# A change to a kernel

A Trainium2 kernel in raw Bass. Each change is traced through the code before it is run; then its result is given, and at the end why.

## The inputs

From the reference program:

~~~python
kernel_name = 'mk_adj_resnorm_d2_adj_r2_372e08'
_drawn_inputs = setup_inputs
def setup_inputs(seed: int=0):
    np.random.seed(seed)
    _w = jnp.asarray
    def _rec_inputs():
        import jax
        import jax.numpy as jnp
        _gk = jax.random.key(seed)
        x = -0.0004776 + 1.001 * jax.random.normal(jax.random.fold_in(_gk, 1), (1354, 512), jnp.float32)
        _a = jax.random.bernoulli(jax.random.fold_in(_gk, 2), 0.0118168, (1354, 1354))
        _a = jnp.logical_or(_a, jnp.eye(1354, dtype=bool))
        _af = _a.astype(jnp.float32)
        adj = _af
        return (x, adj)
    x, adj = _rec_inputs()
    def _L0_gnn_setup():
        import jax, jax.numpy as jnp
        import numpy as np
        N, H, E, HEADS = (1500, 512, 10000, 8)
        DK = H // HEADS
        key = jax.random.key(seed)
        k1, k2, k3, k4 = jax.random.split(key, 4)
        inst_feature = jax.random.normal(k1, (N, H), dtype=jnp.float32)
        rel_pair_index = jax.random.randint(k2, (E, 2), 0, N, dtype=jnp.int64)
        agg = jnp.zeros((N, N), dtype=jnp.float32)
        agg = agg.at[rel_pair_index[:, 0], rel_pair_index[:, 1]].set(1.0)
        agg = agg.at[jnp.arange(N), jnp.arange(N)].set(1.0)
        std = float(np.sqrt(2.0 / (H + DK)))
        Wq = jax.random.normal(k3, (H, H), dtype=jnp.float32) * std
        Wk = jax.random.normal(k4, (H, H), dtype=jnp.float32) * std
        bq = jnp.zeros((H,), dtype=jnp.float32)
        bk = jnp.zeros((H,), dtype=jnp.float32)
        return {'inst_feature': inst_feature, 'aggregator_matrix': agg, 'rel_pair_index': rel_pair_index, 'Wq': Wq, 'bq': bq, 'Wk': Wk, 'bk': bk}
    _L0_gnn_all = _L0_gnn_setup()
    _L0_gnn_in = {k: v for k, v in _L0_gnn_all.items() if k in ('rel_pair_index', 'Wq', 'bq', 'Wk', 'bk')}
    del _L0_gnn_all
    def _L1_gnn_setup():
        import jax, jax.numpy as jnp
        import numpy as np
        N = 4096
        D = 512
        def adjacent_mat(adj):
            adj = adj + jnp.eye(adj.shape[0], dtype=adj.dtype)
            deg = jnp.sum(adj, axis=1)
            dinv = jnp.where(deg > 0, deg ** (-0.5), 0.0).astype(adj.dtype)
            return dinv[:, None] * adj * dinv[None, :]
        key = jax.random.key(seed)
        k1, k2 = jax.random.split(key)
        x = jax.random.normal(k1, (N, D), dtype=jnp.float32)
        Coefficient2 = 1e-08 * jnp.ones((N, N), dtype=jnp.float32)
        A = jax.random.uniform(k2, (N, N), dtype=jnp.float32)
        return {'x': x, 'Coefficient2': Coefficient2, 'A': A}
    _L1_gnn_all = _L1_gnn_setup()
    _L1_gnn_in = {k: v for k, v in _L1_gnn_all.items() if k in ()}
    del _L1_gnn_all
    return {'x': x, 'adj': adj, 'L0_gnn_rel_pair_index': _L0_gnn_in['rel_pair_index'], 'L0_gnn_Wq': _L0_gnn_in['Wq'], 'L0_gnn_bq': _L0_gnn_in['bq'], 'L0_gnn_Wk': _L0_gnn_in['Wk'], 'L0_gnn_bk': _L0_gnn_in['bk']}
def setup_inputs(seed=0):
    import zlib
    import numpy as np
    out = dict(_drawn_inputs(seed))
    spreads = {'L0_gnn_bq': (0.0, 0.8), 'L0_gnn_bk': (0.0, 0.8)}
    factors = {'L0_gnn_Wq': 4.81, 'L0_gnn_Wk': 4.595}
    for name, (base, spread) in spreads.items():
        noise = np.random.default_rng([zlib.crc32(name.encode()), seed]).standard_normal(out[name].shape)
        drawn = base * np.exp(spread * noise) if base else spread * noise
        out[name] = jnp.asarray(drawn.astype(out[name].dtype))
    for name, factor in factors.items():
        out[name] = (out[name] * factor).astype(out[name].dtype)
    return out
~~~

## The kernel

This version passes the check below. Parts that the changes do not touch are left out, as marked.

~~~python
import concourse.bass as bass
from concourse import mybir
from concourse.alu_op_type import AluOpType as ALU
from contextlib import ExitStack
import numpy as np
ACT = mybir.ActivationFunctionType
AX = mybir.AxisListType
f32, bf16, f16, i32 = mybir.dt.float32, mybir.dt.bfloat16, mybir.dt.float16, mybir.dt.int32
P = 128
N, H = 1354, 512
HEADS = 8
DK = H // HEADS
E = 10000
C = -(-N // P)
NP = C * P
TAIL = N - (C - 1) * P
EC = -(-E // P)
EFULL = E // EC
EREST = E - EFULL * EC
HC = H // P
# ... lines 21 to 23 left out
E_ZERO = float(np.exp(-DIAG))
FAR = 1e30
XS, ZS = 2048.0, 64.0
EXPONENT = 0x7F800000
# ... lines 28 to 35 stand in the diff
EX_S, EX_0, EX_D, EX_ONE, EX_FIRST, EX_N = 0, HEADS, 2 * HEADS, 3 * HEADS, 3 * HEADS + 1, 3 * HEADS + 2
class Steps:
    def __init__(self, eng, sem, base=0, by=1):
        self.eng, self.sem, self.base, self.by, self.n = eng, sem, base, by, 0
    def __call__(self, instruction):
# ... lines 41 to 47 stand in the diff
        ctx.enter_context(nc.allow_non_contiguous_dma(reason="the adjacency's diagonal"))
        def sb(name, shape, dt):
            return ctx.enter_context(nc.sbuf_tensor(name, shape, dt))
        def sem(name):
            return ctx.enter_context(nc.semaphore(name))
        at = sb("at", [P, C, NP], f16)
        bm = sb("bm", [P, C, NP], f16)
        xs = sb("xs", [P, C, H], f32)
# ... lines 56 to 58 left out
        gath = sb("gath", [P, 2, H], f32)
        gath_u = sb("gath_u", [P, HU], f32)
        gath_t = sb("gath_t", [P, 2, HC, P], f32)
        biases = sb("biases", [1, 2, H], f32)
        slot_cols = sb("slot_cols", [P, P, ECP], f16)
        xt = work[:, 0:2 * C * H].rearrange("p (s c d) -> p s c d", s=2, c=C)
        onehot = work[:, 0:ECP * P].rearrange("p (s c) -> p s c", c=ECP)
        words = work[:, :].bitcast(f32)
        rows_e = words[:, ECP * P // 2:ECP * P // 2 + NP]
        diag = words[:, 0:10 * P].rearrange("p (h s) -> p h s", h=10)
        far = words[:, 10 * P:18 * P].rearrange("p (h s) -> p h s", h=HEADS)
        prod = words[:, 18 * P:18 * P + H]
        k_sb = words[:, 18 * P + H:18 * P + 2 * H]
        zt = u[:, :, :].rearrange("p c d -> p (c d)")[:, 0:C * H].bitcast(f16).rearrange("p (s c d) -> p s c d", s=2, c=C)
        stg = stage[:, :].rearrange("p (s n) -> p s n", s=STAGES)
        w_sb = stage[:, 0:2 * HC * H].rearrange("p (w c n) -> p w c n", w=2, c=HC)
        ident = sb("ident", [P, P], f32)
        ident16 = sb("ident16", [P, P], f16)
# ... lines 77 to 89 left out
        code = sb("code", [P, EC, 3], f16)
# ... lines 91 to 97 left out
        slots = sb("slots", [P, EC, 5], f32)
        scores = sb("scores", [P, EC, HEADS], f32)
        exps = sb("exps", [P, EC, EX_N], f32)
        so = sb("so", [P, 5], f32)
        so_i = sb("so_i", [P, 2], i32)
        other = sb("other", [P, 2], f32)
        ahead = sb("ahead", [P, 1], f32)
        earlier = sb("earlier", [P, 4], f32)
# ... lines 106 to 109 left out
        s8 = sb("s8", [P, HEADS], f32)
# ... lines 111 to 120 left out
        coef = sb("coef", [P, 4], f32)
        one_z = sb("one_z", [P, C], f32)
        one_c = sb("one_c", [P, C], f32)
        one_x = sb("one_x", [P, C], f32)
        a_ii = sb("a_ii", [P, C], f32)
        row3 = sb("row3", [P, C, 3], f32)
        row_a = sb("row_a", [P, C], f32)
        deg = sb("deg", [P, C], f32)
# ... lines 129 to 147 stand in the diff
        stage_in = [sem(f"stage_in{i}") for i in range(STAGES)]
        at_even = sem("at_even")
# ... lines 150 to 155 left out
        peak_found = sem("peak_found")
# ... lines 157 to 160 left out
        x_hi = sem("x_hi")
        x_lo = sem("x_lo")
# ... lines 163 to 169 stand in the diff
        v_step = sem("v_step")
        v_passed = sem("v_passed")
# ... lines 172 to 175 left out
        u_stored = sem("u_stored")
# ... lines 177 to 185 stand in the diff
        l1_turned_sb = sem("l1_turned_sb")
# ... lines 187 to 189 left out
        l1_tile = sem("l1_tile")
# ... lines 191 to 196 left out
        l2_arg = sem("l2_arg")
# ... lines 198 to 204 stand in the diff
        l3_sum = sem("l3_sum")
# ... lines 206 to 217 stand in the diff
        bx_done = sem("bx_done")
# ... lines 219 to 224 stand in the diff
        std1 = sem("std1")
        scaled = sem("scaled")
        out_done = sem("out_done")
        x_rows = x[0:(C - 1) * P, :].rearrange("(c p) d -> p c d", p=P)
# ... lines 229 to 234 left out
        def _(sp):
            sp.wait_ge(pads, 1)
            sp.dma_start(raw[0:EFULL, :, :], pairs[0:EFULL * EC, :].rearrange("(p c) two -> p c two", c=EC)).then_inc(pairs_in, 16)
# ... lines 238 to 245 stand in the diff
                    sp.wait_ge(at_odd if j % 2 else at_even, j // 2 + 1)
                rows = P if k < C - 1 else TAIL
                sp.dma_start(stg[0:rows, k % STAGES, 0:N], adj_t[k * P:k * P + rows, :]).then_inc(stage_in[k % STAGES], 16)
            sp.dma_start(a_ii[:, 0:C - 1].rearrange("p (c o) -> p c o", o=1), bass.AP(tensor=adj_t.tensor, offset=0, ap=[[N + 1, P], [P * (N + 1), C - 1], [1, 1]])).then_inc(aii_in, 16)
            sp.dma_start(a_ii[0:TAIL, C - 1:C],
                         bass.AP(tensor=adj_t.tensor, offset=(C - 1) * P * (N + 1), ap=[[N + 1, TAIL], [1, 1]])).then_inc(aii_in, 16)
            sp.dma_start(biases[0:1, 0, :], bq.rearrange("(o n) -> o n", o=1)).then_inc(bias_in, 16)
            sp.dma_start(biases[0:1, 1, :], bk.rearrange("(o n) -> o n", o=1)).then_inc(bias_in, 16)
            sp.wait_ge(at_even, (C + 1) // 2)
# ... lines 255 to 268 left out
        def _(pool):
# ... lines 270 to 282 left out
            pool.iota(slot_id[:, :], pattern=[[P, EC]], base=0, channel_multiplier=1, **imp).then_inc(consts, 1)
# ... lines 284 to 286 left out
            for c in range(EC):
                pool.indirect_dma_start(out=kept[:, c:c + 1], out_offset=None, in_=adj_flat,
                                        in_offset=bass.IndirectOffsetOnAxis(ap=at_idx[:, c:c + 1], axis=0)).then_inc(kept_in, 16)
            def pool_wait(signal, value):
# ... lines 291 to 313 stand in the diff
            act.wait_ge(scale_ready, 1)
            for k in range(C):
                act.activation(xt[:, 0, k, :], xs[:, k, :], ACT.Copy, scale=scale[:, 0:1]).then_inc(x_hi, 1)
                if k % 2 == 0:
# ... lines 318 to 321 left out
                    act.activation(at[0:rows, k, 0:N], stg[0:rows, k % STAGES, 0:N], ACT.Copy).then_inc(at_even, 1)
            def ax_evacuate(i, bank):
                act.wait_ge(ax_done, i + 1)
                act.activation(u[:, i, 0:H], ps[:, bank, :], ACT.Copy, scale=scale[:, 1:2]).then_inc(ax_out, 1)
            def adj_rows(r):
                for n, (lo, hi) in enumerate(PIECES):
# ... lines 328 to 346 stand in the diff
                    act.wait_ge(l1_turned, 2 * t + w + 1)
                    act.activation(gath_t[:, 1 - w, :, :], ps[:, 4 - w, :].rearrange("p (c s) -> p c s", c=HC),
                                   ACT.Copy).then_inc(l1_turned_sb, 1)
                act.wait_ge(l1_k, t + 1)
                act.activation(k_sb, ps[:, 6, :], ACT.Copy).then_inc(l1_k_sb, 1)
# ... lines 352 to 364 stand in the diff
                               scale=dinv_z[:, i:i + 1]).then_inc(zt_hi, 1)
            for i in range(C):
                act.wait_ge(var1, i + 1)
                act.activation(std[:, i:i + 1], mv[:, i, 1:2], ACT.Sqrt, bias=eps_c[:, 0:1]).then_inc(std1, 1)
        @block.tensor
        def _(pe):
            def together(bank_free, ready, matrix, terms, done):
                def k_step(k, first, last):
                    ready(k)
                    for i in GROUP_A:
                        if first:
                            bank_free(i)
                        for s in range(2):
                            m = pe.matmul(ps[:, i, :], matrix[:, k, i * P:(i + 1) * P], terms[:, s, k, :],
                                          start=first and s == 0, stop=last and s == 1)
                        if last:
                            m.then_inc(done, 1)
                k_step(0, True, False)
# ... lines 383 to 399 stand in the diff
            pe.wait_ge(pads, 7)
            pe.wait_ge(scale_found, 1)
            pe.matmul(ps[:, 7, P:P + 2], ones[0:1, :], peak_i[0:1, 2:4].bitcast(f32), start=True, stop=True).then_inc(scale_row, 1)
            for k in range(C):
                pe.wait_ge(x_lo, k + 1)
                pe.wait_ge(at_odd if k % 2 else at_even, k // 2 + 1)
                for i in GROUP_A:
                    for s in range(2):
                        m = pe.matmul(ps[:, i, :], at[:, k, i * P:(i + 1) * P], xt[:, s, k, :],
# ... lines 409 to 428 stand in the diff
            tiles = loop_tiles(pe)
# ... lines 430 to 444 stand in the diff
                    for c in range(HC):
                        m = pe.matmul(ps[:, 5 + w, :], gath_t[:, w, c, :], w_sb[:, w, c, :], start=False, stop=(c == HC - 1))
                    m.then_inc(done, 1)
                pe.wait_ge(l1_tile, t + 1)
            with pe.Fori(0, tiles) as t:
                with pe.Fori(0, tiles) as o:
                    pe.wait_ge(id_diag, t * tiles + o + 1)
                    pe.matmul(ps[:, 7, 0:2 * P], ones[:, :], words[:, 8 * P:10 * P], start=True, stop=True).then_inc(id_row, 1)
                    pe.wait_ge(s_diag, t * tiles + o + 1)
# ... lines 454 to 477 stand in the diff
            dve.memset(raw[:, :, :], N).then_inc(pads, 1)
            dve.memset(xs[:, C - 1, :], 0.0).then_inc(pads, 1)
            dve.memset(a_ii[:, :], 0.0).then_inc(pads, 1)
            dve.memset(eps_c[:, :], EPS).then_inc(pads, 1)
            dve.memset(at[:, C - 1, :], 0.0).then_inc(pads, 1)
# ... lines 483 to 488 stand in the diff
            dve.wait_ge(pairs_in, 32)
            main(dve.tensor_copy(pf[:, :, :], raw[:, :, :]))
            main(dve.tensor_scalar(pg[:, :, :], pf[:, :, :], 0.0, float(N), ALU.is_lt, ALU.mult))
            main(dve.tensor_tensor(pf[:, :, :], pf[:, :, :], pg[:, :, :], ALU.add))
# ... lines 493 to 497 left out
            main(dve.scalar_tensor_tensor(ok2[:, :], pf[:, :, 1], float(N), pf[:, :, 0], ALU.mult, ALU.add))
            dve.tensor_tensor(at_idx[:, :], ok2[:, :], ok[:, :], ALU.mult).then_inc(idx_ready, 1)
# ... lines 500 to 511 stand in the diff
            dve.wait_ge(scale_row, 1)
            dve.tensor_copy(scale[:, :], ps[:, 7, P:P + 2]).then_inc(scale_ready, 1)
            dve.wait_ge(scale_ready, 1)
            for k in range(C):
                if k % 2:
                    dve.wait_ge(stage_in[k % STAGES], 16 * (k // STAGES + 1))
                    dve.tensor_copy(at[:, k, 0:N], stg[:, k % STAGES, 0:N]).then_inc(at_odd, 1)
                dve.wait_ge(x_hi, k + 1)
                dve.scalar_tensor_tensor(xt[:, 1, k, :], xs[:, k, :], scale[:, 0:1], xt[:, 0, k, :],
                                         ALU.mult, ALU.subtract).then_inc(x_lo, 1)
# ... lines 522 to 528 stand in the diff
                                              ALU.mult, ALU.add))
            main(dve.tensor_reduce(row_a[:, :], row3[:, :, :], AX.X, ALU.add))
            dve.wait_ge(aii_in, 32)
            dve.tensor_scalar(deg[:, :], deg[:, :], 0.5, 1.0, ALU.mult, ALU.add).then_inc(deg_ready, 1)
            main(dve.tensor_tensor(row_a[:, :], row_a[:, :], a_ii[:, :], ALU.subtract))
            main(dve.tensor_copy(u[:, :, H], row_a[:, :]))
            dve.tensor_copy(u[:, :, H + 1], a_ii[:, :]).then_inc(counts_ready, 1)
            main(dve.tensor_scalar(one_c[:, :], row_a[:, :], E_ZERO, 1.0, ALU.mult, ALU.add))
            main(dve.reciprocal(one_z[:, :], one_c[:, :]))
# ... lines 538 to 553 stand in the diff
            dve.tensor_copy(total16[:, :], rank[:, EC - 1:EC]).then_inc(base_in, 1)
            dve.wait_ge(base_done, 1)
            main(dve.tensor_copy(base[:, :], ps[:, 5, 0:2]))
            main(dve.scalar_tensor_tensor(rank[:, :], rank[:, :], base[:, 0:1], ok[:, :], ALU.add, ALU.mult))
            main(dve.tensor_scalar(count_i[:, 0:1], base[:, 1:2], 1.0, float(P - 1), ALU.max, ALU.add))
            dve.tensor_scalar(tiles_i[:, :], count_i[:, 0:1], 7, None, ALU.logical_shift_right).then_inc(tiles_ready, 1)
            tiles = loop_tiles(dve)
            def held(t, table):
                return table[:, bass.ds(t, 1), :].rearrange("p o f -> p (o f)")
            def spread(columns, n):
# ... lines 564 to 590 stand in the diff
                dve.tensor_copy(s8[:, :], held(t, scores)).then_inc(l2_step, 1)
# ... lines 592 to 595 left out
                dve.sem_inc(v_passed, 1)
                with dve.Fori(0, tiles) as o:
# ... lines 598 to 611 left out
                    dve.scalar_tensor_tensor(same_row[:, :], slot_col[:, :], ahead[:, :], same_row[:, :], ALU.is_lt, ALU.mult,
                                             accum_out=earlier[:, 2:3]).then_inc(row_step, 1)
                    one.n += 1
                    one(dve.scalar_tensor_tensor(same_key[:, :], slot_col[:, :], ahead[:, :], same_key[:, :], ALU.is_lt, ALU.mult,
                                                 accum_out=earlier[:, 3:4]))
# ... lines 617 to 625 left out
                dve.tensor_tensor(ex[:, EX_S:EX_S + HEADS], s8[:, :], m8[:, :], ALU.subtract).then_inc(l2_step, 1)
# ... lines 627 to 629 left out
                dve.sem_inc(l2_arg, 1)
                step(dve.tensor_scalar(ex[:, EX_ONE:EX_ONE + 1], earlier[:, 1:2], 0.0, so[:, USED:USED + 1], ALU.is_equal, ALU.mult))
                step(dve.tensor_scalar(ex[:, EX_FIRST:EX_FIRST + 1], earlier[:, 0:1], 0.0, so[:, USED:USED + 1], ALU.is_equal, ALU.mult))
                dve.wait_ge(l2_exp, t + 1)
                step(dve.tensor_scalar(ex[:, EX_S:EX_S + HEADS], ex[:, EX_S:EX_S + HEADS], ex[:, EX_ONE:EX_ONE + 1], None, ALU.mult))
# ... lines 635 to 643 stand in the diff
                step.n += 2
                step(dve.tensor_copy(ex[:, :], held(t, exps)))
                dve.wait_ge(l3_row, t + 1)
                dve.sem_inc(v_passed, 1)
                with dve.Fori(0, tiles) as o:
                    turn = t * tiles + o
                    one = Steps(dve, sum_step, turn * SUM_STEPS)
                    dve.tensor_copy(ex_other[:, :], held(o, exps)).then_inc(sum_step, 1)
# ... lines 652 to 672 left out
                dve.scalar_tensor_tensor(coef[:, 1:2], wcd[:, 1:2], ex[:, EX_ONE:EX_ONE + 1], wcd[:, 0:1], ALU.mult, ALU.subtract).then_inc(l3_step, 1)
                dve.tensor_scalar(coef[:, 2:3], wcd[:, 1:2], alone[:, 2:3], ex[:, EX_FIRST:EX_FIRST + 1], ALU.subtract, ALU.mult).then_inc(l3_step, 1)
                step.n += 2
                step(dve.tensor_scalar(coef[:, 3:4], wcd[:, 2:3], alone[:, 1:2], ex[:, EX_FIRST:EX_FIRST + 1], ALU.subtract, ALU.mult))
                step(dve.scalar_tensor_tensor(coef[:, 3:4], coef[:, 2:3], gath_u[:, H + 1:H + 2], coef[:, 3:4], ALU.mult, ALU.subtract))
                dve.wait_ge(l3_obj, 16 * t + 16)
# ... lines 679 to 712 stand in the diff
                                             zt[:, 0, i, :], ALU.mult, ALU.subtract)
                m.then_inc(zt_lo, 1)
                if i in GROUP_B:
                    dve.wait_ge(zt_lo, i + 1)
                    dve.sem_inc(late_free, 1)
            for i in range(C):
                dve.wait_ge(y_done, i + 1)
                dve.scalar_tensor_tensor(xs[:, i, :], ps[:, i if i in GROUP_A else 6 + (i + 1) % 2, :], 1.0 / ZS, xs[:, i, :],
                                         ALU.mult, ALU.add).then_inc(y_added, 1)
# ... lines 722 to 749 left out
~~~

## The check

Each version is built for the chip and then run in the instruction-level simulator with its race detector on. The run must end, and the outputs must be finite and agree with the reference within bounds. A version can fail by a data race, a semaphore race, a deadlock, NaN or inf, wrong values, a read of memory that it has not written, or a refusal by the build. The simulator fills memory that was never written with NaN and refuses most reads of bytes that still belong to an earlier tile.

## Change 1, to the kernel above

~~~diff
--- before.py
+++ after.py
@@ -28,8 +28,8 @@
 TOP = 127 + 14 + 127
 GROUP_A = list(range(0, 6))
 GROUP_B = list(range(6, C))
+HALF = 6
 PIECES = [(0, 4), (4, 8), (8, C)]
-BATCHES = [[0], [1, 2], [3, 4, 5], list(range(6, C))]
 ECP = EC + EC % 2
 HU = H + 2
 SUB, OBJ, USED, SUB1, KEY = range(5)
@@ -41,7 +41,7 @@
         instruction.then_inc(self.sem, self.by)
         self.n += self.by
         self.eng.wait_ge(self.sem, self.base + self.n)
-LOOP1_STEPS, LOOP2_STEPS, ROW_STEPS, LOOP3_STEPS, SUM_STEPS = 10, 12, 12, 20, 3
+PACK_STEPS, SCORE_STEPS, LOOP2_STEPS, ROW_STEPS, LOOP3_STEPS, SUM_STEPS = 5, 3, 12, 12, 20, 3
 def build(nc, x, adj_t, pairs, wq_t, bq, wk_t, bk, out):
     ctx = ExitStack()
     with ctx:
@@ -129,19 +129,21 @@
         dinv = sb("dinv", [P, C], f32)
         dinv_x = sb("dinv_x", [P, C], f32)
         dinv_z = sb("dinv_z", [P, C], f32)
-        peak = sb("peak", [P, 2], f32)
+        peak = sb("peak", [P, 4], f32)
         peak_i = sb("peak_i", [1, 4], i32)
         scale = sb("scale", [P, 2], f32)
         stats = sb("stats", [P, C, 6], f32)
         mv = sb("mv", [P, C, 2], f32)
         std = sb("std", [P, C], f32)
         rstd = sb("rstd", [P, C], f32)
+        nmr = sb("nmr", [P, C], f32)
+        warm = sb("warm", [P, 1], f32)
         eps_c = sb("eps_c", [P, 1], f32)
         ps = ctx.enter_context(nc.psum_tensor("ps", [P, 8, 512], f32))
         u_rows = nc.dram_tensor("u_rows", [N, HU], f32).ap()
         pads = sem("pads")
         pairs_in = sem("pairs_in")
-        x_in = sem("x_in")
+        x_in = [sem("x_in0"), sem("x_in1")]
         aii_in = sem("aii_in")
         bias_in = sem("bias_in")
         w_in = sem("w_in")
@@ -163,7 +165,7 @@
         ax_done = sem("ax_done")
         ax_out = sem("ax_out")
         a_piece = sem("a_piece")
-        a_out = sem("a_out")
+        piece_free = sem("piece_free")
         bm_ready = sem("bm_ready")
         deg_ready = sem("deg_ready")
         root_ready = sem("root_ready")
@@ -177,9 +179,11 @@
         one_ready = sem("one_ready")
         x_scaled = sem("x_scaled")
         l1_step = sem("l1_step")
+        score_step = sem("score_step")
         l1_onehot = sem("l1_onehot")
         l1_packed = sem("l1_packed")
-        l1_idx = sem("l1_idx")
+        l1_slots = sem("l1_slots")
+        idx_taken = sem("idx_taken")
         l1_sub = sem("l1_sub")
         l1_obj = sem("l1_obj")
         l1_turned = sem("l1_turned")
@@ -198,7 +202,6 @@
         l2_exp = sem("l2_exp")
         l3_step = sem("l3_step")
         sum_step = sem("sum_step")
-        l3_idx = sem("l3_idx")
         l3_diag = sem("l3_diag")
         l3_row = sem("l3_row")
         l3_same = sem("l3_same")
@@ -206,12 +209,14 @@
         l3_sub = sem("l3_sub")
         l3_obj = sem("l3_obj")
         l3_u = sem("l3_u")
-        l3_v = sem("l3_v")
         l3_done = sem("l3_done")
         l3_added = sem("l3_added")
         l3_tile = sem("l3_tile")
+        last_done = sem("last_done")
+        last_added = sem("last_added")
         var0 = sem("var0")
         std0 = sem("std0")
+        nmr_ready = sem("nmr_ready")
         x1_ready = sem("x1_ready")
         xt_hi = sem("xt_hi")
         xt_lo = sem("xt_lo")
@@ -219,6 +224,7 @@
         zt_hi = sem("zt_hi")
         zt_lo = sem("zt_lo")
         y_done = sem("y_done")
+        warmed = sem("warmed")
         y_added = sem("y_added")
         late_free = sem("late_free")
         var1 = sem("var1")
@@ -238,8 +244,9 @@
             sp.dma_start(raw[EFULL:EFULL + 1, 0:EREST, :],
                          pairs[EFULL * EC:E, :].rearrange("(p c) two -> p c two", p=1)).then_inc(pairs_in, 16)
             sp.wait_ge(pads, 4)
-            sp.dma_start(xs[:, 0:C - 1, :], x_rows).then_inc(x_in, 16)
-            sp.dma_start(xs[0:TAIL, C - 1, :], x[(C - 1) * P:N, :]).then_inc(x_in, 16)
+            sp.dma_start(xs[:, 0:HALF, :], x_rows[:, 0:HALF, :]).then_inc(x_in[0], 16)
+            sp.dma_start(xs[:, HALF:C - 1, :], x_rows[:, HALF:C - 1, :]).then_inc(x_in[1], 16)
+            sp.dma_start(xs[0:TAIL, C - 1, :], x[(C - 1) * P:N, :]).then_inc(x_in[1], 16)
             for k in range(C):
                 if k >= STAGES:
                     j = k - STAGES
@@ -291,23 +298,26 @@
                 pool.wait_ge(signal, value)
                 pool.sem_inc(pool_passed, 1)
             tiles = loop_tiles(pool)
+            def take_indices(t, n):
+                pool.tensor_copy(so_i[:, :], slots[:, bass.ds(t, 1), 0:2].rearrange("p o f -> p (o f)")).then_inc(idx_taken, 1)
+                pool_wait(idx_taken, n)
+            def gather_x(w, done):
+                pool.indirect_dma_start(out=gath[:, w, :], out_offset=None, in_=x,
+                                        in_offset=bass.IndirectOffsetOnAxis(ap=so_i[:, w:w + 1], axis=0)).then_inc(done, 16)
             with pool.Fori(0, tiles) as t:
-                pool_wait(l1_idx, t + 1)
-                pool.indirect_dma_start(out=gath[:, 0, :], out_offset=None, in_=x,
-                                        in_offset=bass.IndirectOffsetOnAxis(ap=so_i[:, 0:1], axis=0)).then_inc(l1_sub, 16)
-                pool.indirect_dma_start(out=gath[:, 1, :], out_offset=None, in_=x,
-                                        in_offset=bass.IndirectOffsetOnAxis(ap=so_i[:, 1:2], axis=0)).then_inc(l1_obj, 16)
+                pool_wait(l1_slots, t + 1)
+                take_indices(t, t + 1)
+                gather_x(1, l1_obj)
+                gather_x(0, l1_sub)
                 pool_wait(l1_tile, t + 1)
             pool.wait_ge(u_stored, 16 * C)
             pool.sem_inc(pool_passed, 1)
             with pool.Fori(0, tiles) as t:
-                pool_wait(l3_idx, t + 1)
+                take_indices(t, tiles + t + 1)
                 pool.indirect_dma_start(out=gath_u[:, :], out_offset=None, in_=u_rows,
                                         in_offset=bass.IndirectOffsetOnAxis(ap=so_i[:, 0:1], axis=0)).then_inc(l3_u, 16)
-                pool.indirect_dma_start(out=gath[:, 1, :], out_offset=None, in_=x,
-                                        in_offset=bass.IndirectOffsetOnAxis(ap=so_i[:, 1:2], axis=0)).then_inc(l3_obj, 16)
-                pool.indirect_dma_start(out=gath[:, 0, :], out_offset=None, in_=x,
-                                        in_offset=bass.IndirectOffsetOnAxis(ap=so_i[:, 0:1], axis=0)).then_inc(l3_sub, 16)
+                gather_x(1, l3_obj)
+                gather_x(0, l3_sub)
                 pool_wait(l3_tile, t + 1)
         @block.scalar
         def _(act):
@@ -328,19 +338,20 @@
                     q = 3 * r + n
                     act.wait_ge(a_piece, q + 1)
                     act.activation(bm[:, r, lo * P:hi * P], ps[:, 6 + q % 2, 0:(hi - lo) * P], ACT.Copy,
-                                   accum_out=row3[:, r, n:n + 1]).then_inc(a_out, 1)
+                                   accum_out=row3[:, r, n:n + 1]).then_inc(piece_free, 1)
             for i in GROUP_A:
                 ax_evacuate(i, i)
-            adj_rows(0)
-            for i in GROUP_B:
+            for m, i in enumerate(GROUP_B[:-1]):
+                for r in range(3 * m, min(3 * m + 3, C)):
+                    adj_rows(r)
                 ax_evacuate(i, i - GROUP_B[0])
-                adj_rows(2 * (i - GROUP_B[0]) + 1)
-                adj_rows(2 * (i - GROUP_B[0]) + 2)
+            act.wait_ge(one_ready, 1)
+            for i in range(C):
+                act.activation(xs[:, i, :], xs[:, i, :], ACT.Copy, scale=one_x[:, i:i + 1]).then_inc(x_scaled, 1)
             act.wait_ge(deg_ready, 1)
             act.activation(std[:, :], deg[:, :], ACT.Sqrt).then_inc(root_ready, 1)
-            act.wait_ge(one_ready, 1)
-            for i in range(C):
-                act.activation(xs[:, i, :], xs[:, i, :], ACT.Copy, scale=one_x[:, i:i + 1]).then_inc(x_scaled, 1)
+            ax_evacuate(C - 1, GROUP_B[-1] - GROUP_B[0])
+            act.activation(warm[:, :], eps_c[:, :], ACT.Exp).then_inc(warmed, 1)
             tiles = loop_tiles(act)
             with act.Fori(0, tiles) as t:
                 for w in range(2):
@@ -352,13 +363,14 @@
             with act.Fori(0, tiles) as t:
                 act.wait_ge(l2_arg, t + 1)
                 act.activation(ex[:, 0:3 * HEADS], ex[:, 0:3 * HEADS], ACT.Exp).then_inc(l2_exp, 1)
-            for b, batch in enumerate(BATCHES):
-                lo, hi = batch[0], batch[-1] + 1
-                act.wait_ge(var0, b + 1)
-                act.activation(std[:, lo:hi], mv[:, lo:hi, 1], ACT.Sqrt, bias=eps_c[:, 0:1]).then_inc(std0, 1)
-                for i in batch:
-                    act.wait_ge(x1_ready, i + 1)
-                    act.activation(xt[:, 0, i, :], xs[:, i, :], ACT.Copy, scale=dinv_x[:, i:i + 1]).then_inc(xt_hi, 1)
+            act.activation(warm[:, :], warm[:, :], ACT.Sqrt).then_inc(warmed, 1)
+            for i in range(C):
+                act.wait_ge(var0, i + 1)
+                act.activation(std[:, i:i + 1], mv[:, i, 1:2], ACT.Sqrt, bias=eps_c[:, 0:1]).then_inc(std0, 1)
+                act.wait_ge(nmr_ready, i + 1)
+                act.activation(xs[:, i, :], xs[:, i, :], ACT.Identity, scale=rstd[:, i:i + 1], bias=nmr[:, i:i + 1]).then_inc(x1_ready, 1)
+                act.wait_ge(x1_ready, i + 1)
+                act.activation(xt[:, 0, i, :], xs[:, i, :], ACT.Copy, scale=dinv_x[:, i:i + 1]).then_inc(xt_hi, 1)
             for i in range(C):
                 act.wait_ge(bx_done, i + 1)
                 act.activation(zt[:, 0, i, :], ps[:, i if i in GROUP_A else 6 + i % 2, :], ACT.Copy,
@@ -383,17 +395,22 @@
                 with pe.Fori(1, C - 1) as k:
                     k_step(k, False, False)
                 k_step(C - 1, False, True)
-            def in_turn(bank_free, bank_of, matrix, terms, done, beside=None):
-                with pe.Fori(GROUP_B[0], C) as i:
+            def in_turn(first, last, bank_free, bank_of, matrix, terms, done, beside=None):
+                def one_chunk(i):
                     bank_free(i)
                     for k in range(C):
                         for s in range(2):
                             m = pe.matmul(ps[:, bass.ds(bank_of(i), 1), :].rearrange("p o d -> p (o d)"),
                                           matrix[:, k, bass.ts(i, P)], terms[:, s, k, :],
                                           start=(k == 0 and s == 0), stop=(k == C - 1 and s == 1))
+                        if beside and k < C - 1:
+                            beside(i, k)
                     m.then_inc(done, 1)
-                    if beside:
-                        beside(i)
+                if last - first == 1:
+                    one_chunk(first)
+                else:
+                    with pe.Fori(first, last) as i:
+                        one_chunk(i)
             pe.wait_ge(consts, 7)
             pe.wait_ge(peak_found, 1)
             pe.transpose(ps[0:1, 7, 0:P], peak[:, 0:1], ident[:, :]).then_inc(peak_row, 1)
@@ -409,20 +426,23 @@
                                       start=(k == 0 and s == 0), stop=(k == C - 1 and s == 1))
                     if k == C - 1:
                         m.then_inc(ax_done, 1)
-            def adj_rows(r, odd, wait):
-                for n, (lo, hi) in enumerate(PIECES):
-                    wait(n)
-                    for j in range(lo, hi):
-                        m = pe.matmul(ps[:, 6 + (odd + n) % 2, (j - lo) * P:(j - lo + 1) * P],
-                                      at[:, j, bass.ts(r, P)], ident16[:, :], start=True, stop=True)
-                    m.then_inc(a_piece, 1)
-            adj_rows(0, 0, lambda n: pe.wait_ge(a_out, 1) if n == 2 else None)
-            def two_rows(i):
-                m = i - GROUP_B[0]
-                adj_rows(2 * m + 1, 1, lambda n: pe.wait_ge(a_out, 6 * m + 2 + n))
-                adj_rows(2 * m + 2, 0, lambda n: pe.wait_ge(a_out, 6 * m + 5 + n))
-            in_turn(lambda i: pe.wait_ge(ax_out, i - GROUP_B[0] + 1), lambda i: i - GROUP_B[0],
-                    at, xt, ax_done, beside=two_rows)
+            def adj_piece(i, k):
+                m, a, n = i - GROUP_B[0], k // 3, k % 3
+                if k >= 3 * min(3, C - 3 * m if isinstance(m, int) else 3):
+                    return
+                lo, hi = PIECES[n]
+                pe.wait_ge(piece_free, 9 * m + 3 * a + n + 1)
+                for j in range(lo, hi):
+                    piece = pe.matmul(ps[:, bass.ds((i + a + n) % 2 + 6, 1), (j - lo) * P:(j - lo + 1) * P].rearrange("p o d -> p (o d)"),
+                                      at[:, j, bass.ts(3 * m + a, P)], ident16[:, :], start=True, stop=True)
+                piece.then_inc(a_piece, 1)
+            def ax_bank(i):
+                return i - GROUP_B[0]
+            def ax_free(i):
+                pe.wait_ge(ax_out, ax_bank(i) + 1)
+            in_turn(GROUP_B[0], C - 2, ax_free, ax_bank, at, xt, ax_done, beside=adj_piece)
+            in_turn(C - 2, C - 1, ax_free, ax_bank, at, xt, ax_done, beside=adj_piece)
+            in_turn(C - 1, C, ax_free, ax_bank, at, xt, ax_done)
             pe.wait_ge(base_in, 1)
             pe.matmul(ps[:, 5, 0:1], above16[:, :], total16[:, :], start=True, stop=True)
             pe.matmul(ps[:, 5, 1:2], ones16[:, :], total16[:, :], start=True, stop=True).then_inc(base_done, 1)
@@ -430,15 +450,16 @@
             with pe.Fori(0, tiles) as t:
                 pe.wait_ge(l1_onehot, t + 1)
                 for c in range(EC):
-                    m = pe.matmul(ps[:, 2, 0:3], onehot[:, :, c], code[:, c, :], start=(c == 0), stop=(c == EC - 1))
+                    m = pe.matmul(ps[:, 7, 0:3], onehot[:, :, c], code[:, c, :], start=(c == 0), stop=(c == EC - 1))
                 m.then_inc(l1_packed, 1)
+            pe.wait_ge(w_in, 32)
+            pe.wait_ge(bias_in, 32)
+            with pe.Fori(0, tiles) as t:
                 for w, got in ((1, l1_obj), (0, l1_sub)):
                     pe.wait_ge(got, 16 * t + 16)
                     for c in range(HC):
-                        m = pe.transpose(ps[:, 3 + w, c * P:(c + 1) * P], gath[:, w, c * P:(c + 1) * P], ident[:, :])
+                        m = pe.transpose(ps[:, 2 + w, c * P:(c + 1) * P], gath[:, w, c * P:(c + 1) * P], ident[:, :])
                     m.then_inc(l1_turned, 1)
-                pe.wait_ge(w_in, 32)
-                pe.wait_ge(bias_in, 32)
                 for n, (w, done) in enumerate(((1, l1_k), (0, l1_q))):
                     pe.matmul(ps[:, 5 + w, :], ones[0:1, :], biases[0:1, w, :], start=True, stop=False)
                     pe.wait_ge(l1_turned_sb, 2 * t + 1 + n)
@@ -454,24 +475,27 @@
                     for g in range(2):
                         m = pe.matmul(ps[:, 3 + g, :], ones[:, :], words[:, g * 512:(g + 1) * 512], start=True, stop=True)
                     m.then_inc(s_row, 1)
+            def scatter(done, added, before):
+                for c in range(C):
+                    if c >= 6:
+                        pe.wait_ge(added, before + c - 5)
+                    pe.matmul(ps[:, c % 6, :], rows_e[:, c * P:(c + 1) * P], prod, start=True, stop=True).then_inc(done, 1)
             with pe.Fori(0, tiles) as t:
+                with pe.If(t > 0):
+                    scatter(l3_done, l3_added, C * t)
                 pe.wait_ge(l3_diag, t + 1)
                 pe.matmul(ps[:, 7, 0:P], ones[:, :], diag[:, 8, :], start=True, stop=True).then_inc(l3_row, 1)
                 with pe.Fori(0, tiles) as o:
                     pe.wait_ge(l3_same, t * tiles + o + 1)
                     pe.matmul(ps[:, 6, 0:EX_N], same[:, :], ex_other[:, :], start=True, stop=True).then_inc(l3_sum, 1)
-                pe.wait_ge(l3_v, t + 1)
-                for c in range(C):
-                    if c >= 6:
-                        pe.wait_ge(l3_added, C * t + c - 5)
-                    pe.matmul(ps[:, c % 6, :], rows_e[:, c * P:(c + 1) * P], prod, start=True, stop=True).then_inc(l3_done, 1)
-                pe.wait_ge(l3_tile, t + 1)
+            pe.wait_ge(l3_tile, tiles)
+            scatter(last_done, last_added, 0)
             pe.wait_ge(bm_ready, 1)
             together(lambda i: None, lambda k: pe.wait_ge(xt_lo, k + 1), bm, xt, bx_done)
-            in_turn(lambda i: pe.wait_ge(late_free, i - GROUP_B[0] + 1), lambda i: i % 2 + 6, bm, xt, bx_done)
+            in_turn(GROUP_B[0], C, lambda i: pe.wait_ge(late_free, i - GROUP_B[0] + 1), lambda i: i % 2 + 6, bm, xt, bx_done)
             together(lambda i: pe.wait_ge(zt_lo, i + 1), lambda k: pe.wait_ge(zt_lo, k + 1), at, zt, y_done)
-            in_turn(lambda i: pe.wait_ge(late_free, i - GROUP_B[0] + len(GROUP_B) + 1), lambda i: (i + 1) % 2 + 6,
-                    at, zt, y_done)
+            in_turn(GROUP_B[0], C, lambda i: pe.wait_ge(late_free, i - GROUP_B[0] + len(GROUP_B) + 1),
+                    lambda i: (i + 1) % 2 + 6, at, zt, y_done)
         @block.vector
         def _(dve):
             main = Steps(dve, v_step)
@@ -483,6 +507,9 @@
             dve.memset(at[:, 0:C - 1, N:NP], 0.0).then_inc(pads, 1)
             dve.memset(ones[:, :], 1.0).then_inc(pads, 1)
             dve.sem_inc(late_free, 2)
+            dve.sem_inc(piece_free, 2)
+            dve.sem_inc(l3_done, C)
+            dve.sem_inc(l3_added, C)
             main(dve.memset(ones16[:, :], 1.0))
             main(dve.memset(onecol[:, :], 1.0))
             main(dve.memset(rank16[:, :], 0.0))
@@ -500,12 +527,18 @@
             main(dve.tensor_tensor(code[:, :, 0], pf[:, :, 0], ok[:, :], ALU.mult))
             main(dve.tensor_tensor(code[:, :, 1], pf[:, :, 1], ok[:, :], ALU.mult))
             main(dve.tensor_copy(code[:, :, 2], ok[:, :]))
-            dve.wait_ge(x_in, 32)
-            dve.tensor_reduce(peak[:, 0:1], xs[:, :, :].rearrange("p c d -> p (c d)"), AX.X, ALU.max,
-                              apply_absolute_value=True).then_inc(peak_found, 1)
+            dve.wait_ge(x_in[0], 16)
+            dve.tensor_reduce(peak[:, 1:2], xs[:, 0:HALF, :].rearrange("p c d -> p (c d)"), AX.X, ALU.max,
+                              apply_absolute_value=True).then_inc(v_step, 1)
+            dve.wait_ge(x_in[1], 32)
+            dve.tensor_reduce(peak[:, 2:3], xs[:, HALF:C, :].rearrange("p c d -> p (c d)"), AX.X, ALU.max,
+                              apply_absolute_value=True).then_inc(v_step, 1)
+            main.n += 2
+            dve.wait_ge(v_step, main.n)
+            dve.tensor_tensor(peak[:, 0:1], peak[:, 1:2], peak[:, 2:3], ALU.max).then_inc(peak_found, 1)
             dve.wait_ge(peak_row, 1)
-            main(dve.tensor_reduce(peak[0:1, 1:2], ps[0:1, 7, 0:P], AX.X, ALU.max))
-            main(dve.tensor_scalar(peak_i[:, 0:1], peak[0:1, 1:2].bitcast(i32), EXPONENT, None, ALU.bitwise_and))
+            main(dve.tensor_reduce(peak[0:1, 3:4], ps[0:1, 7, 0:P], AX.X, ALU.max))
+            main(dve.tensor_scalar(peak_i[:, 0:1], peak[0:1, 3:4].bitcast(i32), EXPONENT, None, ALU.bitwise_and))
             main(dve.tensor_scalar(peak_i[:, 1:2], peak_i[:, 0:1], float(32 << 23), None, ALU.max))
             main(dve.tensor_scalar(peak_i[:, 2:3], peak_i[:, 1:2], -1.0, float(TOP << 23), ALU.mult, ALU.add))
             dve.tensor_scalar(peak_i[:, 3:4], peak_i[:, 1:2], float((254 - TOP) * (1 << 23)), None, ALU.add).then_inc(scale_found, 1)
@@ -522,7 +555,7 @@
             dve.wait_ge(consts, 7)
             main(dve.tensor_copy(slot_cols[:, :, :], slot_row[:, :].rearrange("p (s o) -> p s o", o=1).to_broadcast([P, P, ECP])))
             for r in range(C):
-                dve.wait_ge(a_out, 3 * r + 3)
+                dve.wait_ge(piece_free, 3 * r + 5)
                 main(dve.scalar_tensor_tensor(bm[:, r, :], bm[:, r, :], 1.0, at[:, r, :], ALU.mult, ALU.add,
                                               accum_out=deg[:, r:r + 1]))
                 main(dve.scalar_tensor_tensor(bm[:, r, r * P:(r + 1) * P], ident16[:, :], 2.0, bm[:, r, r * P:(r + 1) * P],
@@ -538,16 +571,6 @@
             main(dve.tensor_scalar(one_c[:, :], one_z[:, :], E_ZERO, None, ALU.mult))
             main(dve.tensor_tensor(one_x[:, :], one_c[:, :], a_ii[:, :], ALU.mult))
             dve.scalar_tensor_tensor(one_x[:, :], one_z[:, :], 1.0, one_x[:, :], ALU.add, ALU.subtract).then_inc(one_ready, 1)
-            dve.wait_ge(root_ready, 1)
-            main(dve.reciprocal(dinv[:, :], std[:, :]))
-            main(dve.tensor_scalar(dinv_x[:, :], dinv[:, :], XS, None, ALU.mult))
-            dve.tensor_scalar(dinv_z[:, :], dinv[:, :], 0.5 * ZS / XS, None, ALU.mult).then_inc(bm_ready, 1)
-            for i in range(C):
-                dve.wait_ge(ax_out, i + 1)
-                dve.wait_ge(x_scaled, i + 1)
-                dve.scalar_tensor_tensor(xs[:, i, :], u[:, i, 0:H], one_c[:, i:i + 1], xs[:, i, :],
-                                         ALU.mult, ALU.add).then_inc(v_step, 1)
-                main.n += 1
             dve.wait_ge(kept_in, 16 * EC)
             main(dve.scalar_tensor_tensor(ok[:, :], kept[:, :], 1.0, ok[:, :], ALU.is_equal, ALU.mult))
             main(dve.tensor_tensor_scan(rank[:, :], onecol[:, :], ok[:, :], 0.0, ALU.mult, ALU.add))
@@ -564,27 +587,43 @@
                 return columns.rearrange("p (h o) -> p h o", o=1).to_broadcast([P, n, P])
             def eyes(n):
                 return ident[:, :].rearrange("p (o s) -> p o s", o=1).to_broadcast([P, n, P])
+            dve.wait_ge(ax_done, C)
             with dve.Fori(0, tiles) as t:
-                step = Steps(dve, l1_step, t * LOOP1_STEPS)
+                step = Steps(dve, l1_step, t * PACK_STEPS)
                 step(dve.tensor_copy(rank16[:, 0:EC], rank[:, :]))
                 dve.tensor_tensor(onehot, rank16[:, :].rearrange("p (o c) -> p o c", o=1).to_broadcast([P, P, ECP]),
                                   slot_cols[:, :, :], ALU.is_equal).then_inc(l1_onehot, 1)
                 step(dve.tensor_scalar(rank[:, :], rank[:, :], -float(P), None, ALU.add))
                 dve.wait_ge(l1_packed, t + 1)
-                step(dve.tensor_copy(so[:, 0:3], ps[:, 2, 0:3]))
-                dve.tensor_copy(so_i[:, :], so[:, 0:2]).then_inc(l1_idx, 1)
-                step(dve.tensor_scalar(other[:, 0:1], so[:, SUB:SUB + 1], so[:, USED:USED + 1], None, ALU.add))
-                step(dve.tensor_scalar(so[:, SUB1:SUB1 + 1], other[:, 0:1], -1.0, None, ALU.add))
-                step(dve.scalar_tensor_tensor(so[:, KEY:KEY + 1], so[:, SUB:SUB + 1], float(N), so[:, OBJ:OBJ + 1],
-                                              ALU.mult, ALU.add))
-                step(dve.tensor_copy(held(t, slots), so[:, :]))
+                step(dve.tensor_copy(so[:, 0:3], ps[:, 7, 0:3]))
+                dve.scalar_tensor_tensor(so[:, KEY:KEY + 1], so[:, SUB:SUB + 1], float(N), so[:, OBJ:OBJ + 1],
+                                         ALU.mult, ALU.add).then_inc(l1_step, 1)
+                step.n += 1
+                step(dve.tensor_scalar(so[:, SUB1:SUB1 + 1], so[:, SUB:SUB + 1], so[:, USED:USED + 1], -1.0, ALU.add, ALU.add))
+                dve.tensor_copy(held(t, slots), so[:, :]).then_inc(l1_slots, 1)
+                assert step.n == PACK_STEPS, step.n
+                dve.wait_ge(l1_slots, t + 1)
+            dve.wait_ge(root_ready, 1)
+            main(dve.reciprocal(dinv[:, :], std[:, :]))
+            main(dve.tensor_scalar(dinv_x[:, :], dinv[:, :], XS, None, ALU.mult))
+            dve.tensor_scalar(dinv_z[:, :], dinv[:, :], 0.5 * ZS / XS, None, ALU.mult).then_inc(bm_ready, 1)
+            for i in range(C):
+                dve.wait_ge(ax_out, i + 1)
+                dve.wait_ge(x_scaled, i + 1)
+                dve.scalar_tensor_tensor(xs[:, i, :], u[:, i, 0:H], one_c[:, i:i + 1], xs[:, i, :],
+                                         ALU.mult, ALU.add).then_inc(v_step, 1)
+                main.n += 1
+            with dve.Fori(0, tiles) as t:
+                step = Steps(dve, score_step, t * SCORE_STEPS)
+                step(dve.tensor_copy(so[:, :], held(t, slots)))
                 dve.wait_ge(l1_q, t + 1)
                 dve.wait_ge(l1_k_sb, t + 1)
                 step(dve.tensor_tensor(prod, ps[:, 5, :], k_sb, ALU.mult))
                 step(dve.tensor_reduce(s8[:, :], prod.rearrange("p (h d) -> p h d", h=HEADS), AX.X, ALU.add))
-                step(dve.tensor_scalar(held(t, scores), s8[:, :], 1.0 / float(DK) ** 0.5, so[:, USED:USED + 1], ALU.mult, ALU.mult))
-                assert step.n == LOOP1_STEPS, step.n
-                dve.sem_inc(l1_tile, 1)
+                dve.tensor_scalar(held(t, scores), s8[:, :], 1.0 / float(DK) ** 0.5, so[:, USED:USED + 1],
+                                  ALU.mult, ALU.mult).then_inc(l1_tile, 1)
+                assert step.n == SCORE_STEPS, step.n
+                dve.wait_ge(l1_tile, t + 1)
             with dve.Fori(0, tiles) as t:
                 step = Steps(dve, l2_step, t * LOOP2_STEPS)
                 dve.tensor_copy(so[:, :], held(t, slots)).then_inc(l2_step, 1)
@@ -635,9 +674,14 @@
                 step(dve.tensor_copy(held(t, exps), ex[:, :]))
                 assert step.n == LOOP2_STEPS, step.n
             with dve.Fori(0, tiles) as t:
+                with dve.If(t > 0):
+                    for c in range(C):
+                        dve.wait_ge(l3_done, C * t + c + 1)
+                        dve.tensor_tensor(xs[:, c, :], xs[:, c, :], ps[:, c % 6, :], ALU.subtract).then_inc(l3_added, 1)
+                    dve.wait_ge(l3_added, C * t + C)
+                    dve.sem_inc(v_passed, 1)
                 step = Steps(dve, l3_step, t * LOOP3_STEPS)
                 step(dve.tensor_copy(so[:, :], held(t, slots)))
-                dve.tensor_copy(so_i[:, :], so[:, 0:2]).then_inc(l3_idx, 1)
                 dve.tensor_scalar(diag[:, 8, :], ident[:, :], so[:, SUB1:SUB1 + 1], None, ALU.mult).then_inc(l3_diag, 1)
                 dve.tensor_scalar(rows_e, node_row[:, :], so[:, SUB1:SUB1 + 1], None, ALU.is_equal).then_inc(l3_step, 1)
                 dve.memset(z_sum[:, :], 0.0).then_inc(l3_step, 1)
@@ -679,34 +723,27 @@
                 step(dve.tensor_scalar(prod, gath[:, 1, :], coef[:, 1:2], None, ALU.mult))
                 step(dve.scalar_tensor_tensor(prod, gath_u[:, 0:H], coef[:, 2:3], prod, ALU.mult, ALU.subtract))
                 dve.wait_ge(l3_sub, 16 * t + 16)
-                dve.scalar_tensor_tensor(prod, gath[:, 0, :], coef[:, 3:4], prod, ALU.mult, ALU.subtract).then_inc(l3_v, 1)
-                for c in range(C):
-                    dve.wait_ge(l3_done, C * t + c + 1)
-                    dve.tensor_tensor(xs[:, c, :], xs[:, c, :], ps[:, c % 6, :], ALU.subtract).then_inc(l3_added, 1)
-                dve.wait_ge(l3_added, C * t + C)
+                dve.scalar_tensor_tensor(prod, gath[:, 0, :], coef[:, 3:4], prod, ALU.mult, ALU.subtract).then_inc(l3_tile, 1)
                 assert step.n == LOOP3_STEPS, step.n
-                dve.sem_inc(l3_tile, 1)
-            def statistics(batch):
-                for i in batch:
+            def first_norm(i):
+                dve.wait_ge(std0, i + 1)
+                main(dve.reciprocal(rstd[:, i:i + 1], std[:, i:i + 1]))
+                dve.scalar_tensor_tensor(nmr[:, i:i + 1], mv[:, i, 0:1], -1.0, rstd[:, i:i + 1], ALU.mult, ALU.mult).then_inc(nmr_ready, 1)
+            def low_term(i):
+                dve.wait_ge(xt_hi, i + 1)
+                dve.scalar_tensor_tensor(xt[:, 1, i, :], xs[:, i, :], dinv_x[:, i:i + 1], xt[:, 0, i, :],
+                                         ALU.mult, ALU.subtract).then_inc(xt_lo, 1)
+            for i in range(C + 2):
+                if i < C:
+                    dve.wait_ge(last_done, i + 1)
+                    dve.tensor_tensor(xs[:, i, :], xs[:, i, :], ps[:, i % 6, :], ALU.subtract).then_inc(last_added, 1)
+                    dve.wait_ge(last_added, i + 1)
                     main(dve.bn_stats(stats[:, i, :], xs[:, i, :]))
-                    main(dve.bn_aggr(mv[:, i, :], stats[:, i, :]))
-                dve.sem_inc(var0, 1)
-            def low_terms(batch):
-                for i in batch:
-                    dve.wait_ge(xt_hi, i + 1)
-                    dve.scalar_tensor_tensor(xt[:, 1, i, :], xs[:, i, :], dinv_x[:, i:i + 1], xt[:, 0, i, :],
-                                             ALU.mult, ALU.subtract).then_inc(xt_lo, 1)
-            statistics(BATCHES[0])
-            for b, batch in enumerate(BATCHES):
-                lo, hi = batch[0], batch[-1] + 1
-                dve.wait_ge(std0, b + 1)
-                main(dve.reciprocal(rstd[:, lo:hi], std[:, lo:hi]))
-                for i in batch:
-                    dve.tensor_scalar(xs[:, i, :], xs[:, i, :], mv[:, i, 0:1], rstd[:, i:i + 1],
-                                      ALU.subtract, ALU.mult).then_inc(x1_ready, 1)
-                if b + 1 < len(BATCHES):
-                    statistics(BATCHES[b + 1])
-                low_terms(batch)
+                    dve.bn_aggr(mv[:, i, :], stats[:, i, :]).then_inc(var0, 1)
+                if 1 <= i < C + 1:
+                    first_norm(i - 1)
+                if i >= 2:
+                    low_term(i - 2)
             for i in range(C):
                 dve.wait_ge(zt_hi, i + 1)
                 m = dve.scalar_tensor_tensor(zt[:, 1, i, :], ps[:, i if i in GROUP_A else 6 + i % 2, :], dinv_z[:, i:i + 1],
~~~

### Trace

1. Hunks in order.
- Constants: `HALF = 6` enters and `BATCHES` goes; step counts are split into PACK 5 and SCORE 3.
- `peak` widens to 4 columns; `nmr` and `warm` are new; `x_in` becomes two semaphores.
- `a_out` becomes `piece_free`. New are `score_step`, `l1_slots`, `idx_taken`, `last_done`, `last_added`, `nmr_ready`, `warmed`. `l1_idx`, `l3_idx` and `l3_v` go.
- SP: x is loaded in halves.
- Pool: indices come from `slots` through its own `tensor_copy` into `so_i`, and the gathers are reordered.
- ACT: three adjacency rows per chunk, chunk 10 evacuated last, warm activations, per-chunk normalisation.
- PE: adjacency pieces go between k steps; packing uses bank 7; transposes go to `2 + w`; the scatter is deferred.
- DVE: seeds for `piece_free`, `l3_done`, `l3_added`; a split peak; separate packing and score loops; a deferred subtraction; a skewed normalisation loop.

2. Sizes: C = 11, TAIL = 74, EC = 79, ECP = 80, GROUP_B = 6..10. The peak waits for `x_in[0]` at 16 before chunks 0..5, and for `x_in[1]` at 32 (two DMAs) before chunks 6..10. `main.n += 2` matches two `v_step` increments and is followed by the wait. Column 3 is written before its bitcast is read. The split peak is sound.

3. Do the piece counts fit? Piece q = 9m + 3a + n waits `piece_free >= q + 1`, and DVE seeds 2. Pieces 0 and 1 pass on the seed; piece 2 waits 3, ACT's first evacuation. ACT cannot increment before piece 0, so no foreign increment can meet the early waits. Bank: PE uses `(i + a + n) % 2 + 6` with i = m + 6, and ACT uses `6 + q % 2`; both have the parity of m + a + n. First piece: bank 6 on both. Middle, i = 8, a = 1, n = 0: q = 21, bank 7 on both. Last, i = 9, a = 1, n = 2: q = 32, bank 6 on both; k = 6 returns because C - 9 = 2 rows remain. DVE's wait for row 10 is 35 = 33 + 2.

4. Can that interleaving deadlock? Chunk 6 waits for `ax_out` 1, given by ACT before its rows. For chunk 9 ACT needs `ax_done` 9 before rows 9 and 10, and chunk 8 gives it. Chunk 10 waits for `ax_out` 5, long reached. ACT then waits for `one_ready`, which DVE reaches from the row sums and `aii_in`, and only then evacuates bank 4. No cycle appears.

5. The packing loop writes `onehot`, words 0..5119, over `xt`, which PE reads until chunk 10. `dve.wait_ge(ax_done, C)` closes this. Bank 7 was last held by piece 31, whose evacuation DVE awaited. Steps count 5 for packing (rank16, rank, so, KEY, SUB1) and 3 for scores, so the asserts hold.

6. The transposes moved. Who reads banks `2 + w`? PE runs w = 1 first: `ps[:, 2 + w, ...]` puts the object rows in bank 3 and increments `l1_turned` to 1. Then w = 0 puts the subject rows in bank 2, `l1_turned` 2. The ACT lines lie between two hunks and are unchanged: `act.wait_ge(l1_turned, 2 * t + w + 1)` and `act.activation(gath_t[:, 1 - w, :, :], ps[:, 4 - w, :]...`. With ACT's w = 0 it reads bank 4 into `gath_t[:, 1]`; with w = 1 it reads bank 3 into `gath_t[:, 0]`.

7. Did the old pair agree? Old PE wrote `3 + w`: object in bank 4, subject in bank 3. ACT read 4 then 3, in agreement. Now bank 4 holds what was last left there: the A·x sums of chunk 10 (`ax_bank(10)` = 4), with x scaled up. `gath_t[:, 1]` receives those, and `gath_t[:, 0]` receives the object rows, so K is computed from stale sums and Q from the object rather than the subject. Bank 2 is read by nobody. Hunk bounds check this: the ACT hunk covers old lines 328 to 346, the next starts at 352, and the five printed lines between are those of the old kernel.

8. Does that read fail otherwise first? Bank 4 was fully written by PE, and ACT itself evacuated it after `ax_done` 11, so it is neither unwritten nor racing. Bank 3's transposes precede `l1_turned` 2. The padded columns of `at` were zeroed, so the data are finite. The scores flow through `prod`, `s8` and `scores` into the softmax, where the maximum `m8` is subtracted before `ACT.Exp`; the lines forming `m8` are partly left out. Finite wrong weights are the likely form.

9. How many edges are touched? About 10000 · (1354/1500)² · 0.0118 gives about 96 kept pairs, standard deviation near 10. `tiles` is then almost surely 1, with about 100 live slots and their object weights wrong. Those rows then spread through both normalised products.

10. The deferred scatter: inside `pe.If(t > 0)` PE runs `scatter(l3_done, l3_added, C * t)` reading `prod` and `rows_e`, with no wait on `l3_tile >= t`; the `l3_v` wait was removed, and `l3_diag` comes afterwards. With two tiles PE could read `prod` while DVE writes it. With one tile the branch never runs, and the final scatter follows `pe.wait_ge(l3_tile, tiles)`. This is a latent race that these inputs should not reach.

11. The skewed tail: `xt[:, 0, 9]` is words 2304..2559, on top of `prod`. ACT writes it after `nmr_ready` 10, which DVE gives in trip i = 10 after `last_done` 11, so the scatter is over. `xt[:, 1, 9]` on `rows_e` comes at trip 11. Trip 0 only reaches `var0`; trip 1 waits for `std0` 1, which ACT gives. PE's c = 6 waits for `last_added` 1. These are ordered.

12. Pool: `slots` is read after `l1_slots`, and `so_i` is rewritten only after `l1_tile`, by which time both gathers have landed. `Identity` with pointer scale and bias fits ACT's scale-and-bias form. The second `warm` activation follows waits that depend on later ACT results.

13. Weighing: the bank mismatch occurs in every run, with a finite stale operand and no hazard for the detector. The missing wait before the in-loop scatter needs more than 128 kept pairs. The forecast is wrong values; the residual doubts are overflow on the way and a second tile.

Verdict before the run: it gives wrong values (chance of passing: 3 in 100).

### Result

The version failed with a data race.

~~~text
PsumBankConflict: PSUM bank conflict (core 0): PE WRITE(ps) and the earlier Activation READ(ps) both use PSUM bank 3, partitions 0-31, and nothing orders them: the earlier instruction is Activation instruction #60 and engine PE is only synchronized with Activation instructions through #59.
Prior Instruction I-572 : ACT Activation wait:S[ax_done]>=10 out=[dt.float32@u_set+4626:[[5654, 128], [1, 512]]] in=[dt.float32@ps_set+1536:[[4096, 128], [1, 512]], 0, dt.float32@scale_set+1:[[2, 128], [1, 1]], 0] func=ActivationFunctionType.Copy  update:S[ax_out]++1
Current Instruction I-1607 :  PE Matmult wait:S[l1_obj]>=R[PE_tmp_1604] out=[dt.float32@ps_set+1536:[[4096, 128], [1, 128]]] in=[dt.float32@ident_set:[[128, 128], [1, 128]], dt.float32@gath_set+512:[[1024, 128], [1, 128]]] start_tensor_calc=True stop_tensor_calc=True is_transpose=True tile_size=(128, 128) tile_position=(0, 0) 
~~~

## Trying a fix

The message sets the PE transpose into bank 3 (`I-1607`, waiting on `l1_obj`) against the Activation read `I-572`, which waits for `ax_done` 10: the evacuation of chunk 9. PE's last `ax_out` wait is 5, and the last piece orders it only through Activation #59. `l1_obj` follows packing, which now precedes DVE's `ax_out` waits. A repair must make PE wait for `ax_out` C - 1 = 10; banks 2 and 3 are then free, and chunk 10 may still be read from bank 4. Steps 6 and 7 found the mismatch of `4 - w`; ACT must read `3 - w`. Two slips are alike. After its scatter PE has waited only for `last_added` 5, so `together` can overwrite banks 0 to 4 before DVE subtracts chunks 6 to 10. The in-loop scatter lacks `l3_tile`, as step 10 says.

~~~diff
--- before.py
+++ after.py
@@ -357,5 +357,5 @@
                 for w in range(2):
                     act.wait_ge(l1_turned, 2 * t + w + 1)
-                    act.activation(gath_t[:, 1 - w, :, :], ps[:, 4 - w, :].rearrange("p (c s) -> p c s", c=HC),
+                    act.activation(gath_t[:, 1 - w, :, :], ps[:, 3 - w, :].rearrange("p (c s) -> p c s", c=HC),
                                    ACT.Copy).then_inc(l1_turned_sb, 1)
                 act.wait_ge(l1_k, t + 1)
@@ -455,4 +455,5 @@
             pe.wait_ge(w_in, 32)
             pe.wait_ge(bias_in, 32)
+            pe.wait_ge(ax_out, C - 1)
             with pe.Fori(0, tiles) as t:
                 for w, got in ((1, l1_obj), (0, l1_sub)):
@@ -483,4 +484,5 @@
             with pe.Fori(0, tiles) as t:
                 with pe.If(t > 0):
+                    pe.wait_ge(l3_tile, t)
                     scatter(l3_done, l3_added, C * t)
                 pe.wait_ge(l3_diag, t + 1)
@@ -492,5 +494,5 @@
             scatter(last_done, last_added, 0)
             pe.wait_ge(bm_ready, 1)
-            together(lambda i: None, lambda k: pe.wait_ge(xt_lo, k + 1), bm, xt, bx_done)
+            together(lambda i: pe.wait_ge(last_added, min(i + 7, C)), lambda k: pe.wait_ge(xt_lo, k + 1), bm, xt, bx_done)
             in_turn(GROUP_B[0], C, lambda i: pe.wait_ge(late_free, i - GROUP_B[0] + 1), lambda i: i % 2 + 6, bm, xt, bx_done)
             together(lambda i: pe.wait_ge(zt_lo, i + 1), lambda k: pe.wait_ge(zt_lo, k + 1), at, zt, y_done)
~~~

`ax_out` 10 orders chunk 9's read before the transposes, and ACT needs nothing from them to reach it. Object and subject rows now reach their own halves of `gath_t`. For bank i, `last_added` i + 7, capped at 11, covers its last subtraction, which needs only the scatter and ACT, so no cycle forms. The waits add no increments, so every count stands. What remains is a further hidden fault in the long change, perhaps near a left-out line. Chance of passing: 80 in 100.

The patched version passed the check.

The run confirms the four edits together; the patched version was not run on a chip. Waiting for `ax_out` 10 closes the bank 3 race and lets chunk 10's evacuation stay late; it gives up any overlap of the transposes with chunk 9's. No run tested `3 - w`, the `last_added` waits or the `l3_tile` wait alone. The last needs a second tile, which step 9 makes unlikely. Bank 5 needs only `last_added` 6, not 11, but bank 4 needs 11 anyway. Before the patch bank 5 was open as well, since `last_added` 5 does not cover chunk 5.

Two sentences of the try need correcting. PE's last piece waits for `piece_free` 33, which covers ACT's evacuations only through piece 30. The order through Activation #59, the evacuation of piece 32, comes from DVE's wait for `piece_free` 35, which stands before `base_in`. Nor must the new wait stand on PE: a DVE wait for `ax_out` 10 before packing would order the transposes too, through `l1_slots` and `l1_obj`.

## Why change 1 failed

The deciding rule comes from the message: a PSUM bank's new writer must be ordered after another engine's earlier reader of the same bank and quadrant, here by a wait of its own or through a chain of waits. Formerly DVE ran `dve.wait_ge(ax_out, i + 1)` for all chunks before packing, so every gather into `gath`, and each transpose behind it, came after all evacuations. The wait that the change puts above packing, `dve.wait_ge(ax_done, C)`, counts PE's sums and not ACT's reads.

The same rule decides the second place, read from the code and shown by no message. PE's `l3_tile` wait used to stand after all of DVE's subtractions, so `together` found banks 0 to 5 read. Now the final scatter's subtractions run beside normalisation, and `xt_lo` 1 comes in trip 2, before chunks 5 to 10 are subtracted. PE must be ordered after each bank's last subtraction before `together` writes that bank.

The Trainium skill's PSUM page says a TensorE write overlapping a ScalarE read in one bank and quadrant raises `PSUM_COLLISION`. Chunk 10's sums, packing and a gather lie between chunk 9's sums, which the read of bank 3 waits for, and the transposes, so an overlap on a chip is unlikely but not excluded (not run).

The trace in hindsight. Step 8 went wrong. It closed bank 3 with "Bank 3's transposes precede `l1_turned` 2", which orders the next reader, and never asked who had read bank 3 before. Step 5 accepted `dve.wait_ge(ax_done, C)` for `onehot`, correctly, but no step noted that the moved block carried the `ax_out` waits. Following `l1_obj` back through `l1_slots` to DVE's waits, beside `ax_evacuate(i, i - GROUP_B[0])` for i = 9, would have shown the gap.

Step 11 followed the tail's SBUF overlaps and PE's wait at c = 6, but not the PSUM banks that `together` writes next.

Steps 6 and 7 found a real fault in the banks ACT reads; the patched version has `3 - w`. The race stopped the run first, so wrong values never showed. Step 13 weighed only this fault and step 10's, and left out the bank 3 race, which needs no second tile. Step 10's missing wait is in the patched version as `pe.wait_ge(l3_tile, t)`; no message showed that race.

To carry over. When a block of waits moves below a loop, list every PSUM bank whose earlier reader those waits covered, and trace the new writer's semaphore back to that read. A wait on the producer's count (`ax_done`) does not stand in for one on the reader's count (`ax_out`).
